# A change to a kernel

A Trainium2 kernel in raw Bass. Each change is traced through the code before it is run; then its result is given, and at the end why.

## The kernel

This version passes the check below. Parts that the changes do not touch are left out, as marked.

~~~python
from contextlib import ExitStack
import concourse.bass as bass
from concourse import mybir
ALU = mybir.AluOpType
ACT = mybir.ActivationFunctionType
AX_X = mybir.AxisListType.X
F32 = mybir.dt.float32
BF16 = mybir.dt.bfloat16
I32 = mybir.dt.int32
U8 = mybir.dt.uint8
P = 128
RING = 16
HALF = RING // 2
BIG = 1.0e38
LN_EPS = 1e-5
SM_EPS = 1e-16
def free(ap, dims, offset=0):
    return bass.AP(ap.tensor, ap.offset + offset, [list(ap.ap[0]), *[list(d) for d in dims]])
# ... lines 19 to 26 left out
):
    N, D = x.shape
    E = src.shape[0]
    RELS = emb_rel.shape[0]
    H = att_src.shape[0]
    NP = 125
    NB = N // NP
    assert NB * NP == N and D == 64
    C = -(-E // (P * RING)) * RING
    EP = P * C
# ... lines 37 to 39 left out
    TILES = -(-E // P)
    KP = -(-C // P) * P
    WN = 3
    WB = -(-NP // WN)
    NW = NB * WB
# ... lines 45 to 59 left out
    HD = H * D
    BANK = 512
    PERB = 4
    TW16 = 16
    NW16 = -(-N // TW16)
    K16 = -(-(TILES + NW16 - 1) // 8) * 8
    G16 = -(-K16 // P)
    CH = 8
    NCH = -(-TILES // CH)
    LT = NCH * CH
    SLOTS = 30
    assert LT == C and TW16 * H == P
    assert CH * (SLOTS - 2) - 1 >= NW16 + K16 - (TILES + NW16 - 1) + CH
    WIDE = 3 * N
    LOW = WIDE + 1
    LC = 512
    LG = 7
    LCHUNKS = EP // LC
# ... lines 78 to 80 left out
    assert LGROUPS * LG * LC == EP and MIX <= P
    def rows16(g):
        return min(P, K16 - g * P)
    ctx = ExitStack()
    with ctx:
        def sb(name, shape, dt=F32):
            return ctx.enter_context(nc.sbuf_tensor(name, shape, dt))
        def sem(name):
            return ctx.enter_context(nc.semaphore(name))
        def dram(name, shape, dt=F32):
            return nc.dram_tensor(name, shape, dt).ap()
        d_code = dram("d_code", (4, EP), U8)
        d_score = dram("d_score", (LCHUNKS, LC))
        d_dense = dram("d_dense", (EP, 3))
        d_pos = dram("d_pos", (OG, P), I32)
        d_blk = dram("d_blk", (NB, P, 2 * N))
        d_h3 = dram("d_h3", (N, D))
        d_stash = dram("d_stash", (NCH, P, CH * D))
        d_dst = dram("d_dst", (EP, 1))
        d_start = dram("d_start", (N, 1))
        d_wsum = dram("d_wsum", (EP, 1))
        d_tab = dram("d_tab", (3 * G16, P), I32)
        d_sum3 = dram("d_sum3", (EP, H))
# ... lines 104 to 110 stand in the diff
        ones = sb("ones", [P, P])
        ones_bf = ones.bitcast(BF16)
        tri = sb("tri", [NP, NP])
        iota_all = sb("iota_row", [P, max(KP, K16)])
# ... lines 115 to 117 left out
        zero_bf = sb("zero_bf", [P, BANK], BF16)
# ... lines 119 to 140 left out
        arena = sb("arena", [P, SLOTS * CH * D])
# ... lines 142 to 149 left out
        HT = arena[0:D, NB * D:NB * D + N].rearrange("p (b n) -> p b n", b=NB)
        at = NB * D + N
        look_t = arena[:, at:at + 4 * P].bitcast(BF16).rearrange("p (s m) -> p s m", s=2)
        CODES = 3 * LG * LC // 4
        at = 2 * CODES
# ... lines 155 to 162 left out
        big = sb("big", [P, NB * HD])
# ... lines 164 to 170 left out
        notst = over(P, C + 8)
        negst = over(P, C + 8)
        cf_sum = sb("cf_sum", [2 * H, P])
        cf_max = sb("cf_max", [2 * H, P])
        cb_sum = sb("cb_sum", [H, P])
        cb_max = sb("cb_max", [H, P])
# ... lines 177 to 192 left out
        qa = sb("qa", [P, K16 * H])
# ... lines 194 to 209 left out
        at = 12 * C
# ... lines 211 to 228 left out
        at = W + (W + 7 * CW + 1) // 2
# ... lines 230 to 252 left out
        TW = WG * P + 8
        rank_in = big[0:NP, 9 * TW:9 * TW + NW]
# ... lines 255 to 279 left out
        at = C * NB // 2
# ... lines 281 to 300 left out
        acc = big[:, 0:NB * HD]
        LAST_BASE = NB * HD - CH * D
        assert LAST_BASE + BANK == NB * HD and NW16 * D <= NB * HD
        base_at = vr_b[0:1, 0:K16 // CH].bitcast(I32)
        slot_at = gone[0:1, 0:K16].bitcast(I32)
        win_at = iota_all[0:1, 0:K16].bitcast(I32)
        marks = s_ring.rearrange("p (b s) m -> p b s m", b=2)
        eq_all = sb("eq16", [P, 2 * CH * TW16])
        eq16 = eq_all.rearrange("p (b s m) -> p b s m", b=2, s=CH)
        r16_f = eq_all[0:1, 0:NW16]
        TABS = 3 * G16
        need_at = bm_b[0:1, 0:K16 // CH].bitcast(I32)
        tab_c = eq_all[0:TABS, 0:P].bitcast(I32)
        tab_f = sb("tab_f", [P, TABS])
        SUMS = 4
        PG = 16
        W3 = H * C
        C2 = C // 2
        look_end = NB * D + N + 4 * P
        fa_half = [arena[:, look_end:look_end + C2 * H], arena[:, 0:C2 * H]]
        M_AT = HI_AT + C * NB // 4
        first_m, first_neg = qa[:, M_AT:M_AT + C], qa[:, M_AT + C:M_AT + 2 * C]
        last_m, last_neg = s_flat[:, 0:C], junk[:, 0:C]
        hT_post = qa[0:D, 0:NW16 * TW16]
        rep_at = NW16 * TW16
        REP = PG * TW16 * H
        self_rep = [qa[0:D, rep_at + j * REP:rep_at + (j + 1) * REP] for j in range(2)]
        assert W3 <= M_AT and M_AT + 2 * C <= qa.shape[1] and rep_at + 2 * REP <= qa.shape[1] and look_end + C2 * H <= AT0
        assert C2 * H <= NB * D + N and C <= RING * P
        NPG = -(-NW16 // PG)
        assert AT0 + 2 * PG * P <= SLOTS * CH * D
# ... lines 332 to 334 left out
        start_i = sb("start_i", [NP, NB], I32)
        last_i = sb("last_i", [NP, NB], I32)
        nfl = sb("nfl", [NP, 4, NB])
# ... lines 338 to 343 stand in the diff
        names = """consts preinc pads edges_in weights_in x_in vecs_in zero_ready fills_zero wtr wtr_sb vproj
            h_ready ht_psum ht_sb node_mm asd_sb codes_ready codes_out cnt_ready
            rows_in rows_tr rows_sb hist_s hist_used tri_in tri_done idx_ready
# ... lines 347 to 353 stand in the diff
            look_mm look_used look_sum blk_used ct_tr ct_sb ct_used
            rows_in_src srcf_ready lin_tr lin_sb dst_out start_out r16_in r16_tr k16_ready k16_tr k16_sb tab16_out
            rows16_in rows16_ready rows16_tr rows16_sb tabs_in h3_out stash_got0 stash_got1 stash_out0 stash_out1 chunk_ok
            places_ready chunk_in0 chunk_in1 chunk_in2 chunk_in3 acc_zero marks_ready step_mm step_added
            post_tr post_sb0 post_sb1 post_mm post_out
            code_in0 code_in1 lk_ready lk_hot lk_mm lk_prod lk_acc score_sb score_out score_in""".split()
        S = {n: sem(n) for n in names}
        def bank(j, parts, cols, at=0):
            return PS[0:parts, j * BANK + at:j * BANK + at + cols]
        def agg_psum():
            return free(PS[0:NP, 0:1], [[D, NB], [1, D]])
        def packed(t, w):
            return free(t[0:NP, 0, 0:1], [[w, NB], [1, w]])
        def col(buf, j, w):
            return free(buf[:, 0:1], [[w, C]], j)
# ... lines 369 to 371 left out
        al_rows = arena[:, SLOTS * CH * D - G16 * P * H:]
        PREFILL = (SLOTS * CH * D - G16 * P * H) // (CH * D)
        def al_cols(u):
            h, half = u // 2, u % 2
            first = half * PERB * P
            n = min(PERB * P, K16 - first)
            return free(qa[:, 0:1], [[H, n]], first * H + h), n
        def stash_turns(i):
            return i // 2 + 1
# ... lines 381 to 387 stand in the diff
        OV_BANK = 6
        block = ctx.enter_context(nc.Block())
        @block.sync
        def _(sp):
# ... lines 392 to 419 left out
            for j, v in enumerate((b_msg, b_upd, bias_att, b2, ln1_g, ln1_b, ln2_g, ln2_b)):
                sp.dma_start(vec[:, j, :], rows_on_all(v, P)).then_inc(S["vecs_in"], 16)
            sp.wait_ge(S["codes_ready"], 1)
            for j, t in enumerate(code_out):
                sp.dma_start(d_code[j].rearrange("(p c) -> p c", p=P), t).then_inc(S["codes_out"], 16)
            sp.dma_start(d_dense.rearrange("(p c) k -> p (c k)", p=P), big[:, 9 * C:12 * C]).then_inc(S["dense_out"], 16)
            sp.dma_start(d_dst.rearrange("(p c) k -> p (c k)", p=P), junk[:, 0:C]).then_inc(S["dst_out"], 16)
            sp.wait_ge(S["scan_ready"], 1)
            sp.dma_start(d_wsum.rearrange("(p c) k -> p (c k)", p=P), w_sum).then_inc(S["codes_out"], 16)
            def stash():
                for i in range(NCH):
                    h = i % 2
                    if i == FILL_AT + 2:
                        sp.wait_ge(S["fill_out"], 16 * NB * 2)
                        for j in range(2):
                            sp.dma_start(fa_half[j], d_fa3.rearrange("(p c) k -> p (c k)", p=P)[:, j * C2 * H:(j + 1) * C2 * H]).then_inc(S["fill_in"], 16)
# ... lines 436 to 442 stand in the diff
            sp.wait_ge(S["fill_out"], 16 * NB)
            sp.wait_ge(S["codes_out"], 16 * 5)
            sp.dma_start(fa0, d_fa0.rearrange("(p c) k -> p (c k)", p=P)).then_inc(S["fill_in"], 16)
            sp.wait_ge(S["alpha_ready"], 1)
            sp.dma_start(d_al0.rearrange("(p c) k -> p (c k)", p=P), qa[:, 0:C]).then_inc(S["alpha_out"], 16)
# ... lines 448 to 450 left out
            for b in range(BB):
                sp.dma_start(wide_in[:, b, :], d_blk[b, :, 0:N]).then_inc(S[f"blk_in{b}"], 16)
            with sp.Fori(0, (NB - 1) // BB - 1) as i:
                for b in range(BB):
                    sp.wait_ge(S["blk_used"], BB * i + (b + 1))
                    sp.dma_start(wide_in[:, b, :], d_blk[bass.ds(BB * i + (b + BB), 1), :, 0:N].rearrange("o p m -> p (o m)")).then_inc(S[f"blk_in{b}"], 16)
            sp.wait_ge(S["blk_used"], NB - BB)
            sp.dma_start(wide_in[:, 0, :], d_blk[NB - 1, :, 0:N]).then_inc(S["blk_in0"], 16)
            sp.wait_ge(S["blk_used"], NB)
            sp.wait_ge(S["ct_used"], 7 * (NB + 1))
            for t in range(2 * GROUPS * 3):
# ... lines 462 to 466 left out
                sp.dma_start(w_tile(j)[:, 0:nd, :], d_blk[PERB * g:PERB * g + nd, :, N + first * NP:N + first * NP + n].rearrange("b p m -> p b m")).then_inc(S[f"tile_in{j}"], 16)
            for j, v in enumerate((att_src, att_dst)):
# ... lines 469 to 472 left out
            sp.dma_start(d_h3.rearrange("(b p) f -> p b f", p=NP), Hn[:]).then_inc(S["h3_out"], 16)
            sp.wait_ge(S["ht_sb"], 3)
            sp.dma_start(d_hT, HT.rearrange("p b n -> p (b n)")).then_inc(S["ht_out"], 16)
# ... lines 476 to 485 stand in the diff
                if g >= 2:
                    sp.wait_ge(S["post_mul"], g - 1)
                n = (min(NW16, PG * (g + 1)) - PG * g) * TW16 * H
                sp.dma_start(self_rep[g % 2][:, 0:n], bass.AP(d_self.tensor, d_self.offset + g * REP, [[0, D], [1, n]])).then_inc(S[f"rep_in{g % 2}"], 16)
# ... lines 490 to 493 left out
        def _(pool):
# ... lines 495 to 501 left out
            nc.gpsimd.memset(zero_bf[:], 0.0)
            nc.gpsimd.memset(ones[:], 1.0)
            nc.gpsimd.memset(ident[:], 0.0)
# ... lines 505 to 507 left out
            nc.gpsimd.affine_select(out=ident[:], in_=ident[:], compare_op=ALU.not_equal, fill=1.0,
# ... lines 509 to 528 left out
            def tiles(table, first, end):
                for i in range(first, end):
                    h = i % 2
                    if i >= 2:
                        pool.wait_ge(S[f"stash_out{h}"], 16 * (stash_turns(i) - 1))
                    for s in range(CH):
                        pool.indirect_dma_start(ring[:, HALF * h + s, :], None, table,
                                                bass.IndirectOffsetOnAxis(ap=idx_lin[:, CH * i + s:CH * i + s + 1], axis=0)).then_inc(S[f"stash_got{h}"], 16)
            def node_rows(table, into, at):
                for b in range(NB):
                    pool.indirect_dma_start(into[:, b, :], None, table,
                                            bass.IndirectOffsetOnAxis(ap=at[:, b:b + 1], axis=0),
                                            bounds_check=EP - 1, oob_is_err=False).then_inc(S["nodes_in"], 16)
            def to_starts(table, vals, done):
                for b in range(NB):
                    pool.indirect_dma_start(table, bass.IndirectOffsetOnAxis(ap=start_i[:, b:b + 1], axis=0),
# ... lines 545 to 551 stand in the diff
            pool.wait_ge(S["k5_ready"], 1)
            pool.wait_ge(S["dense_out"], 16)
            for g in range(DG):
                pool.indirect_dma_start(drow[:, g * 3 * P:(g + 1) * 3 * P], None, d_dense,
                                        bass.IndirectOffsetOnAxis(ap=tk5_i[:, g:g + 1], axis=0)).then_inc(S["drows_in"], 16)
# ... lines 557 to 562 left out
            node_rows(d_wsum, free(norm[:, 0:1], [[1, NB], [1, 1]]), last_i)
# ... lines 564 to 569 left out
                pool.indirect_dma_start(dst16[0:n, g * P:(g + 1) * P], None, dst_rows,
                                        bass.IndirectOffsetOnAxis(ap=tk16_i[0:n, g:g + 1], axis=0)).then_inc(S["rows16_in"], 16)
            pool.wait_ge(S["h3_out"], 16)
            pool.wait_ge(S["lin_sb"], 1)
# ... lines 574 to 580 stand in the diff
            pool.wait_ge(S["alpha_out"], 16 * 2)
            alpha_rows = d_al3.rearrange("(t e) k -> t (e k)", e=P)
            for g in range(G16):
# ... lines 584 to 593 stand in the diff
                act.wait_ge(S["ln_var"], turn + 1)
                nc.scalar.activation(st[:, 2, :], st[:, 1, :], ACT.Sqrt).then_inc(S["ln_root"], 1)
            def turned(turn):
                act.wait_ge(S["ht_psum"], turn + 1)
# ... lines 598 to 603 left out
            def reload(c, need):
# ... lines 605 to 609 left out
                act.dma_start(arena[:, c % SLOTS * CH * D:(c % SLOTS + 1) * CH * D], d_stash[c]).then_inc(S[f"chunk_in{c % 4}"], 16)
# ... lines 611 to 615 left out
            act.dma_start(free(r16_f, [[1, NW16], [1, 1]]), bass.AP(d_start.tensor, d_start.offset, [[0, 1], [TW16, NW16], [1, 1]]), allow_slow_non_contiguous=True).then_inc(S["r16_in"], 16)
# ... lines 617 to 619 left out
            for g in range(LGROUPS):
                buf, done = codes[g % 2], S[f"code_in{g % 2}"]
                if g >= 2:
                    act.wait_ge(S["lk_prod"], LG * (g - 1))
                for j, q, first, n in ((0, 0, 0, NP), (1, 1, 0, TH), (2, 2, 0, 3 * NB), (3, 2, 3 * NB, 6)):
                    act.dma_start(buf[first:first + n, q, :], bass.AP(d_code.tensor, d_code.offset + j * EP + g * LG * LC, [[0, n], [1, LG * LC]])).then_inc(done, 16)
            act.wait_ge(S["lk_acc"], LCHUNKS)
            for g in range(2):
                n = min(P, LCHUNKS - P * g)
                nc.scalar.activation(score_sb[0:n, g, :], bank(5 + g, n, LC), ACT.Copy).then_inc(S["score_sb"], 1)
            act.wait_ge(S["score_sb"], 2)
# ... lines 631 to 637 stand in the diff
                act.wait_ge(S["drows_tr"], u + 1)
                n = min(PERB, 3 * DG - PERB * u) * P
                nc.scalar.activation(dcols[:, u * BANK:u * BANK + n], bank(u % 8, P, n), ACT.Copy).then_inc(S["drows_sb"], 1)
            act.wait_ge(S["kpos_sb"], 1)
# ... lines 642 to 644 left out
            act.wait_ge(S["exp_in"], 1)
            nc.scalar.activation(qa[:, 0:C], qa[:, 0:C], ACT.Exp).then_inc(S["exp_done"], 1)
            def part_out(i, c, u, p):
# ... lines 648 to 654 left out
                for q in range(3):
                    last = nc.scalar.activation(free(blk[:, 0:1], [[NP, NB], [WN, n], [1, WN]], q * N + p * QB * WN),
                                                free(PS[:, 0:1], [[1, NB], [BANK // 2, n], [NB, WN]], half * 3 * BANK + q * CW), ACT.Copy)
                if n < QB:
                    last = nc.scalar.activation(free(blk[:, 0:1], [[N, 3], [NP, NB], [1, WN - 1]], NP - WN + 1),
                                                free(PS[:, 0:1], [[CW, 3], [1, NB], [NB, WN - 1]], half * 3 * BANK + (QB - 1) * (BANK // 2) + NB), ACT.Copy)
                last.then_inc(S["share_sb"], 1)
            def store(i, c, u):
# ... lines 663 to 665 left out
                to = d_blk[b] if i is None else d_blk[bass.ds(2 * i + b, 1)].rearrange("o p m -> p (o m)")
                act.dma_start(to, wides[u][:, 0:2 * N]).then_inc(S[f"blk_out{u}"], 16)
            def agg_rows(i, n):
                act.wait_ge(S["agg_done"], n + 3 if i is None else 2 * i + (n + 3))
                to = agg_sb[:, n + 1, :] if i is None else agg_sb[:, bass.ds(2 * i + (n + 1), 1), :].rearrange("p a f -> p (a f)")
                nc.scalar.activation(to, bank(7, NP, D), ACT.Copy).then_inc(S["agg_out"], 1)
# ... lines 672 to 719 left out
            for u in range(G16 // PERB):
                n = min(PERB * P, K16 - PERB * P * u)
                last = nc.scalar.activation(dst16[:, u * BANK:u * BANK + n], bank(u, P, n), ACT.Copy)
# ... lines 723 to 730 left out
            act.wait_ge(S["look_sum"], LOOK_GROUPS + 1)
            act.wait_ge(S["tab16_out"], 16)
            act.dma_start(slot_at, d_tab[0:G16, :].rearrange("(o g) p -> o (g p)", o=1)[:, 0:K16]).then_inc(S["tabs_in"], 16)
# ... lines 734 to 749 stand in the diff
            for j in range(W3 // BANK, NB * HD // BANK):
                last = nc.scalar.activation(acc[:, j * BANK:(j + 1) * BANK], zero_bf[:], ACT.Copy)
            last.then_inc(S["acc_zero"], 1)
            act.wait_ge(S["ht_out"], 16)
            for c in range(PREFILL):
                reload(c, 0)
            for u in range(AL_UNITS):
                act.wait_ge(S["rows_tr"], u + 1)
                to, n = al_cols(u)
                nc.scalar.activation(to, bank(u % 8, P, n), ACT.Copy).then_inc(S["rows_sb"], 1)
            for c in range(PREFILL - 4, PREFILL):
                act.wait_ge(S[f"chunk_in{c % 4}"], chunk_count(c))
            for c in range(PREFILL):
                act.sem_inc(S["chunk_ok"], 1)
            for c in range(PREFILL, NCH):
# ... lines 765 to 770 stand in the diff
            n = N - PG * TW16 * (NPG - 1)
            act.wait_ge(S["post_mm"], NPG)
            nc.scalar.activation(free(HT[:, 0, 0:1], [[1, n]], PG * TW16 * (NPG - 1)), bank(4 + (NPG - 1) % 2, D, n), ACT.Copy).then_inc(S["post_out"], 1)
# ... lines 774 to 776 left out
            for j in range(-(-N // 500)):
                n = min(500, N - 500 * j)
# ... lines 779 to 782 left out
        def _(pe):
            def turn_nodes(turn):
                pe.wait_ge(S["h_ready"], turn + 1)
                for b in range(NB):
                    last = nc.tensor.transpose(bank(b // PERB, D, NP, (b % PERB) * P), Hn[:, b, :], ident[0:NP, 0:NP])
                last.then_inc(S["ht_psum"], 1)
                pe.wait_ge(S["ht_sb"], turn + 1)
            def zero_banks(first, n, parts=NP):
                for j in range(first, first + n):
                    nc.tensor.matmul(bank(j, parts, BANK), zero_bf[:, 0:parts], zero_bf[:], start=True, stop=True)
            pe.wait_ge(S["consts"], 1)
            pe.wait_ge(S["srcf_ready"], 1)
            for g in range(LT // P + 1):
                n = min(P, LT - g * P)
                tr = nc.tensor.transpose(bank(6 + g // PERB, P, n, g % PERB * P), srow_f[0:n, g * P:(g + 1) * P], ident[0:n, 0:n])
            tr.then_inc(S["lin_tr"], 1)
            pe.wait_ge(S["cnt_ready"], 1)
            nc.tensor.transpose(bank(4, 2 * H, P), chain_in[:, 0:2 * H], ident[:])
            nc.tensor.transpose(bank(4, H, P, P), chain_in[:, 2 * H:3 * H], ident[:]).then_inc(S["chain_tr"], 1)
            chains = [0]
            def chain(w, back=0):
                n = chains[0]
                pe.wait_ge(S["ends_ready"], n + 1)
                nc.tensor.transpose(bank(5, w, P), ends[:, 0:w], ident[:]).then_inc(S["ends_tr"], 1)
                pe.wait_ge(S["carry_in"], n + 1)
                nc.tensor.transpose(bank(6, P, w), carry_row[0:w, back:back + P], ident[0:w, 0:w]).then_inc(S["carry_tr"], 1)
# ... lines 809 to 815 left out
            nc.tensor.transpose(bank(5, D, D), wm[:], ident[0:D, 0:D]).then_inc(S["wtr"], 1)
# ... lines 817 to 841 left out
            pe.wait_ge(S["rank_in"], 1)
            for j in range(3):
                mm = nc.tensor.matmul(bank(j, P, NW // 3), ones[0:NP, :], rank_in[:, j * (NW // 3):(j + 1) * (NW // 3)], start=True, stop=True)
            mm.then_inc(S["r5_tr"], 1)
# ... lines 846 to 860 left out
            pe.wait_ge(S["k5_ready"], 1)
            for j in range(LCHUNKS):
# ... lines 863 to 865 left out
                if j == TABLES_AT:
                    pe.wait_ge(S["r16_in"], 16)
                    nc.tensor.matmul(bank(7, P, NW16), ones[0:1, :], r16_f, start=True, stop=True).then_inc(S["r16_tr"], 1)
                    pe.wait_ge(S["k16_ready"], 1)
                    nc.tensor.transpose(bank(4, TABS, P), tab_f[:], ident[:]).then_inc(S["k16_tr"], 1)
            look_sum_up(LCHUNKS - 1)
            pe.wait_ge(S["drows_in"], 16 * DG)
            pe.wait_ge(S["k5_ready"], 2)
            pe.wait_ge(S["score_sb"], 2)
            for u in range(D_UNITS):
                if u >= 8:
                    pe.wait_ge(S["drows_sb"], u - 7)
# ... lines 878 to 880 left out
                last.then_inc(S["drows_tr"], 1)
            pe.wait_ge(S["drows_sb"], D_UNITS)
            nc.tensor.transpose(bank(7, OG, P), k5[:, 5, WG:DG], ident[:]).then_inc(S["kpos_tr"], 1)
# ... lines 884 to 886 left out
            for g in range(DG):
                tr = nc.tensor.transpose(bank(g // PERB, P, P, g % PERB * P), arow[:, g * P:(g + 1) * P], ident[:])
            tr.then_inc(S["arows_tr"], 1)
# ... lines 890 to 945 left out
            def count_block(n, slot_no, i):
# ... lines 947 to 954 left out
                for g in range(7):
                    pe.wait_ge(S["ct_sb"], 7 * n + (g + 1))
                    for hi in range(PERB * g, min(PERB * g + PERB, NB)):
                        tr = nc.tensor.transpose(bank(4 + g % 4, NP, NP, (hi % PERB) * P),
                                                 blk_in[:, slot_no, hi * NP:(hi + 1) * NP], ident[0:NP, 0:NP])
                    tr.then_inc(S["ct_tr"], 1)
                    if g >= 2:
                        product(g - 2)
                nc.tensor.matmul(bank(7, 2, 2, 508), zero_bf[:, 0:2], zero_bf[:, 0:2], start=True, stop=True).then_inc(S["blk_used"], 1)
# ... lines 964 to 969 left out
            def turn_group(turn, g):
                pe.wait_ge(S["neigh_sb"], turn * GROUPS + g + 1)
                for b in range(PERB * g, min(PERB * g + PERB, NB)):
                    tr = nc.tensor.transpose(bank(0, NP, D, b * D), HT[:, b, :], ident[0:D, 0:D])
# ... lines 974 to 994 left out
            for g in range(G16):
                n = rows16(g)
                tr = nc.tensor.transpose(bank(g // PERB, P, n, g % PERB * P), dst16[0:n, g * P:(g + 1) * P], ident[0:n, 0:n])
            tr.then_inc(S["rows16_tr"], 1)
# ... lines 999 to 1006 left out
            def look_up(j, g):
                pe.wait_ge(S["look_t"], g + (1 + 2))
                pe.wait_ge(S["look_used"], g + 1)
                for s in range(CB):
                    for r in range(3):
                        mm = nc.tensor.matmul(bank(2 * j, P, HN, s * (BANK // 2)), look_t[0:NP, j, s * P:(s + 1) * P],
# ... lines 1013 to 1016 left out
                for j in range(2):
                    turn_hots(1 - j, 2 * i + (j + 1))
                    look_up(j, 2 * i + j)
# ... lines 1020 to 1029 stand in the diff
                    n = rows16(g)
                    tr = nc.tensor.transpose(bank(u % 8, P, n, g % PERB * P),
                                             free(al_rows[0:n, 0:1], [[H, P]], g * P * H + u // 2), ident[0:n, 0:n])
                tr.then_inc(S["rows_tr"], 1)
            pe.wait_ge(S["rows_sb"], AL_UNITS)
            pe.wait_ge(S["places_ready"], 1)
            for j in range(K16 // CH):
                pe.wait_ge(S["marks_ready"], j + 1)
                need = pe.value_load(need_at[:, j:j + 1], min_val=1, max_val=NCH)
                at = nc.values_load_multi_w_load_instructions(
                    slot_at[:, j * CH:(j + 1) * CH], engines=[mybir.EngineType.PE], min_val=0, max_val=(SLOTS * CH - 1) * D,
                    skip_runtime_bounds_check_because="a step's slot is a tile's number modulo the slots")[1]
                place = nc.values_load_multi_w_load_instructions(
                    win_at[:, j * CH:(j + 1) * CH], engines=[mybir.EngineType.PE], min_val=0, max_val=(CH - 1) * D,
                    skip_runtime_bounds_check_because="a window is at most one behind the window of the step before it")[1]
                if j >= SUMS:
                    pe.wait_ge(S["step_added"], j - SUMS + 1)
# ... lines 1047 to 1058 stand in the diff
                        tr = nc.tensor.transpose(bank(w % PG // PERB, D, P, w % PERB * P), acc[:, w * D:(w + 1) * D], ident[:])
                    tr.then_inc(S["post_tr"], 1)
                if g:
                    n = (min(NW16, PG * g) - PG * (g - 1)) * TW16
# ... lines 1063 to 1065 left out
                    for h in range(H):
                        mm = nc.tensor.matmul(bank(4 + (g - 1) % 2, D, n), watt[:, h * D:(h + 1) * D],
                                              free(arena[0:D, 0:1], [[P, n // TW16], [1, TW16]], AT0 + (g - 1) % 2 * PG * P + h * TW16),
# ... lines 1069 to 1071 left out
            for b in range(NB):
                tr = nc.tensor.transpose(bank(0, NP, D, b * D), HT[:, b, :], ident[0:D, 0:D])
            tr.then_inc(S["neigh_tr"], 1)
            turn_nodes(3)
            for j in range(-(-N // 500)):
                n = min(500, N - 500 * j)
# ... lines 1078 to 1084 left out
        def _(v):
            v_ = nc.vector
            done = [0]
            def go(ins, wait=True):
                done[0] += 1
                ins.then_inc(S["dve"], 1)
                if wait:
                    v.wait_ge(S["dve"], done[0])
            def mark(name):
                v.wait_ge(S["dve"], done[0])
                v.sem_inc(S[name], 1)
# ... lines 1096 to 1119 left out
            MAXOP, SUMOP, FILLOP = (ALU.add, ALU.max), (ALU.mult, ALU.add), (ALU.mult, ALU.max)
# ... lines 1121 to 1263 left out
            v.wait_ge(S["r5_tr"], 1)
            v.wait_ge(S["dense_out"], 16)
# ... lines 1266 to 1360 left out
            for j in range(LCHUNKS + 1):
                if j == TABLES_AT + 1:
                    window_tables()
                if j < LCHUNKS:
                    buf, o = codes[j // LG % 2], j % LG * LC
# ... lines 1366 to 1369 left out
                    v_.tensor_scalar(lk[0:TH, 1, j % 2, :], buf[0:TH, 1, o:o + LC], part_f[0:TH, 0:1], None, ALU.is_equal).then_inc(S["lk_hot"], 1)
                if j:
                    buf, o = codes[(j - 1) // LG % 2], (j - 1) % LG * LC
# ... lines 1373 to 1377 left out
            v.wait_ge(S["drows_in"], 16 * DG)
# ... lines 1379 to 1383 left out
            v.wait_ge(S["kpos_tr"], 1)
            go(v_.tensor_copy(pos_c[:], bank(7, OG, P)))
            mark("kpos_sb")
            def softmax0():
# ... lines 1388 to 1394 left out
                scan_one(q, b1, negst, cf_max, MAXOP, -BIG)
                scan_one(b1, b2, negst, cb_max, MAXOP, -BIG, 1)
                go(v_.tensor_tensor(q, q, b2, ALU.subtract))
                mark("exp_in")
                v.wait_ge(S["exp_done"], 1)
                scan_one(q, b1, notst, cf_sum, SUMOP, 0.0)
                scan_one(b1, b2, notst, cb_sum, FILLOP, 0.0, 1)
                go(v_.reciprocal(b0, b2))
                go(v_.tensor_tensor(q, q, b0, ALU.mult))
                mark("alpha_ready")
            def masks():
                for m, flags, back in ((first_m, notst[:, 0:C], 0), (last_m, notst[:, 1:C + 1], 1)):
                    go(v_.memset(m, 0.0))
                    at = heads(m, 0, 1, back)
                    go(v_.tensor_tensor_scan(at, heads(flags, 0, 1, back), at, 1.0, *FILLOP))
                go(v_.tensor_scalar(first_neg, first_m, 1.0, BIG, ALU.subtract, ALU.mult))
                go(v_.tensor_scalar(last_neg, last_m, 1.0, BIG, ALU.subtract, ALU.mult))
            def heads(t, j, w, back):
                if back:
                    return bass.AP(t.tensor, t.offset + j + (C - 1) * w, [list(t.ap[0]), [-w, C]])
                return free(t[:, 0:1], [[w, C]], j)
            def row_carry(buf, cf, ops, neutral, back, meanwhile=None):
                v.wait_ge(S["dve"], done[0])
                go(v_.tensor_copy(ends[:, 0:H], free(buf[:, 0:1], [[1, H]], 0 if back else (C - 1) * H)))
# ... lines 1419 to 1423 left out
                rim = P if back else 0
                go(v_.memset(carry_row[0:H, rim:rim + 1], neutral))
                def turned(t, first=0):
                    return bass.AP(t.tensor, t.offset + first + P - 1, [list(t.ap[0]), [-1, P]]) if back else t[:, first:first + P]
                go(v_.tensor_tensor_scan(turned(carry_row[0:H, :], 1 - back), turned(cf[0:H, :]), turned(bank(5, H, P)), neutral, *ops))
                mark("carry_in")
# ... lines 1430 to 1445 stand in the diff
                        go(v_.tensor_tensor_scan(free(sm[:, 0:1], [[H, C2]], h * C2 * H + j), notst[:, h * C2:(h + 1) * C2], free(fa_half[h][:, 0:1], [[H, C2]], j),
                                                 sm[:, (C2 - 1) * H + j:(C2 - 1) * H + j + 1] if h else 0.0, *SUMOP), False)
                    v.wait_ge(S["dve"], done[0])
# ... lines 1449 to 1476 stand in the diff
                    part = wa_tab[:, (2 * r + first) * DP:(2 * r + first + 1) * DP]
                    go(v_.tensor_copy(part, whole))
                    if r < 2:
                        go(v_.tensor_tensor(left, whole, part, ALU.subtract))
                    whole = left
            v.wait_ge(S["drows_sb"], D_UNITS)
            go(v_.tensor_copy(key_tab[:, 0:DP], d_lo))
            go(v_.tensor_scalar(key_tab[:, DP:2 * DP], d_c, -1.0, float(NP + 1), ALU.max, ALU.min))
# ... lines 1485 to 1502 left out
            def overflow(i, b, u):
# ... lines 1504 to 1506 left out
                with v.Fori(o0, o1) as k:
# ... lines 1508 to 1518 left out
                    for q in range(3):
                        to = blk[:, q, bass.ds(place, WN), :]
# ... lines 1521 to 1557 left out
            v.wait_ge(S["nodes_in"], 16 * NB)
# ... lines 1559 to 1581 left out
            go(v_.tensor_scalar(Hn[:], Hn[:], 0.0, None, ALU.max))
            mark("h_ready")
            v.wait_ge(S["node_mm"], 3)
            go(v_.tensor_copy(asd[:], bank(7, NP, 2 * H * NB).rearrange("p (b k) -> p b k", b=NB)))
# ... lines 1586 to 1592 stand in the diff
            go(v_.tensor_copy(src_left.rearrange("p (h g) -> p h g", h=H), free(asd[:, 0, 0:1], [[1, H], [2 * H, NB]])))
            for r in range(3):
                part = src_parts[:, r * HN:(r + 1) * HN]
                go(v_.tensor_copy(part, src_left))
                if r < 2:
                    go(v_.tensor_tensor(src_left, src_left, part, ALU.subtract))
# ... lines 1599 to 1604 left out
            def pick(j, g):
                v.wait_ge(S["look_mm"], g + (1 + 2))
                v.wait_ge(S["look_sum"], g + 1)
                v_.tensor_tensor(picked.rearrange("p (s h k) -> p s h k", s=CB, h=H),
                                 free(PS[:, 0:1], [[BANK // 2, CB], [NB, H], [1, NB]], 2 * j * BANK),
                                 hi_look[:, bass.ds(CB * g, CB), :, :], ALU.mult).then_inc(S["look_used"], 1)
            def sum_up(g):
                v.wait_ge(S["look_used"], g + (1 + 2))
                v_.tensor_reduce(qa[:, bass.ds(CB * H * g, CB * H)], picked.rearrange("p (s k) -> p s k", k=NB),
# ... lines 1614 to 1628 left out
            v.wait_ge(S["tabs_in"], 48)
            v.wait_ge(S["acc_zero"], 1)
            def step_marks(j):
# ... lines 1632 to 1634 left out
                go(v_.tensor_tensor(eq, free(iota_bf[:, 0:1], [[0, CH], [1, TW16]]),
                                    free(dst16[:, 0:1], [[1, CH], [0, TW16]], j * CH), ALU.is_equal))
                go(v_.tensor_tensor(marks[:, j % 2].rearrange("p s (h d) -> p s h d", h=H),
                                    free(eq_all[:, 0:1], [[TW16, CH], [0, H], [1, TW16]], j % 2 * CH * TW16),
                                    free(qa[:, 0:1], [[H, CH], [1, H], [0, TW16]], j * CH * H), ALU.mult))
                mark("marks_ready")
            go(v_.tensor_scalar(base_at, free(win_at, [[CH, K16 // CH]]), float(LAST_BASE), None, ALU.min))
            go(v_.tensor_tensor(win_at.rearrange("p (j s) -> p j s", s=CH), win_at.rearrange("p (j s) -> p j s", s=CH),
                                free(base_at, [[1, K16 // CH], [0, CH]]), ALU.subtract))
            mark("places_ready")
            step_marks(0)
# ... lines 1646 to 1658 stand in the diff
                if g == 0:
                    v.wait_ge(S["hT_in"], 16)
                if g >= 2:
                    v.wait_ge(S["post_mm"], g - 1)
                go(v_.tensor_tensor(sums_t.rearrange("p (w h t) -> p w h t", w=nw, h=H),
                                    free(self_rep[g % 2][:, 0:1], [[TW16 * H, nw], [1, H], [H, TW16]]),
                                    free(hT_post[:, 0:1], [[TW16, nw], [0, H], [1, TW16]], PG * TW16 * g), ALU.mult))
                mark("post_mul")
                v.wait_ge(S["post_tr"], g + 1)
                go(v_.tensor_tensor(sums_t, sums_t, PS[0:D, 0:nw * P], ALU.add))
# ... lines 1669 to 1703 left out
~~~

## The check

Each version is built for the chip and then run in the instruction-level simulator with its race detector on. The run must end, and the outputs must be finite and agree with the reference within bounds. A version can fail by a data race, a semaphore race, a deadlock, NaN or inf, wrong values, a read of memory that it has not written, or a refusal by the build. The simulator fills memory that was never written with NaN and refuses most reads of bytes that still belong to an earlier tile. The race detector takes semaphore waits and drains, with what follows from them, as order. Queue order serves between TensorE's matmuls and transposes, except in the row-tile case below; on another engine it does not order a compute instruction's write after an earlier compute instruction's read, whatever the distance. It also counts as data races, when nothing orders them, two engines on one PSUM bank and 32-partition quadrant, reads included; two matmuls from different row tiles of one tiling mode into one bank and quadrant; and two Pool instructions in which different Q7 cores both read or both write the same 16 partitions, the cores being counted from each operand's start partition. A wait on an engine's compute instruction covers its earlier compute instructions. Most reads of SBUF or PSUM bytes last written under another tensor's name are refused, padding included.

## Change 1, to the kernel above

~~~diff
--- before.py
+++ after.py
@@ -104,7 +104,8 @@
         d_self = dram("d_self", (NW16 * TW16, H))
         d_hT = dram("d_hT", (D, N))
         d_fa0 = dram("d_fa0", (EP, 1))
-        d_fa3, d_fb3 = dram("d_fa3", (EP, H)), dram("d_fb3", (EP, H))
+        d_fa3, d_max3 = dram("d_fa3", (EP, H)), dram("d_max3", (EP, H))
+        d_esc = dram("d_esc", (NW16 * TW16, H))
         d_al0, d_al3 = dram("d_al0", (EP, 1)), dram("d_al3", (EP, H))
         PS = ctx.enter_context(nc.psum_tensor("PS", [P, 8 * BANK], F32))
         ident = sb("ident", [P, P])
@@ -338,6 +339,11 @@
         asd = sb("asd", [NP, NB, 2 * H])
         nmx = sb("nmx", [NP, NB, H])
         nself = sb("nself", [NP, NB, H])
+        nsum = sb("nsum", [NP, NB, H])
+        WH = NW16 // 2
+        esc_w = asd[0:WH, :, :].rearrange("p b k -> p (b k)")[:, 0:2 * P]
+        esc = eq_all[:, 0:NW16]
+        assert 2 * WH == NW16 and 2 * P <= NB * 2 * H and NW16 <= 2 * CH * TW16
         ends = sb("ends", [P, 2 * H])
         carry_row = sb("carry_row", [2 * H, P + 1])
         carry = sb("carry", [P, 2 * H])
@@ -347,7 +353,7 @@
             ends_ready ends_tr carry_in carry_tr chain_tr scan_ready scan_out
             nodes_in fill_out fill_in alpha_ready alpha_out tab_ready dve
             ln_var ln_root x_done out_done watt_in wasd_ready ff1 ff1_sb exp_in
-            exp_done nmx_ready own_out self_in self_out ht_out hT_in rep_in0 rep_in1 post_mul dense_out rank_in r5_tr k5_ready drows_in drows_tr drows_sb kpos_tr kpos_sb
+            exp_done nmx_ready max_out self_out esc_tr ht_out hT_in rep_in0 rep_in1 post_mul dense_out rank_in r5_tr k5_ready drows_in drows_tr drows_sb kpos_tr kpos_sb
             pos_out pos_in dense_ready hot_ready one_ready part_done share_sb blk_out0 blk_out1 agg_done agg_out arows_in arows_tr
             blk_ready ov_hot ov_ready ov_mm ov_used r5_row r5_col
             blk_in0 blk_in1 blk_in2 tile_in0 tile_in1 tile_in2 tile_used neigh_sb neigh_tr look_hot look_tr look_t
@@ -381,7 +387,9 @@
         def chunk_count(c):
             return 16 * (c // 4 + 1)
         assert NCH % 2 == 0
-        FILL_AT, LOOK_AT, ROWS_AT = 24, 40, 58
+        FILL_AT, LOOK_AT, ROWS_AT, NODES_AT = 24, 40, 50, 84
+        NODE_STEP = K16 // CH - 7
+        assert NCH - 2 <= NODE_STEP
         def of_part(i, c, m=1):
             return m * c if i is None else 2 * PARTS * m * i + m * c
         assert QB * BANK // 2 <= 3 * BANK and 3 * CW <= BANK // 2
@@ -436,7 +444,7 @@
                     sp.wait_ge(S[f"stash_got{h}"], CH * 16 * stash_turns(i))
                     sp.dma_start(d_stash[i], ring[:, HALF * h:HALF * (h + 1), :].rearrange("p s f -> p (s f)")).then_inc(S[f"stash_out{h}"], 16)
             sp.wait_ge(S["zero_ready"], 1)
-            for d in (d_fa0, d_fa3, d_fb3):
+            for d in (d_fa0, d_fa3):
                 flat = d.rearrange("e k -> (e k)")
                 for j in range(d.shape[1]):
                     sp.dma_start(flat[j * EP:(j + 1) * EP].rearrange("(p c) -> p c", p=P), zrow[:]).then_inc(S["fills_zero"], 16)
@@ -476,10 +484,9 @@
             pad = zero_bf[0:NW16 * TW16 - N, 0:2 * H].bitcast(F32)
             sp.dma_start(d_self[N:NW16 * TW16, :], pad).then_inc(S["self_out"], 16)
             sp.wait_ge(S["ht_out"], 16)
+            sp.dma_start(d_esc[N:NW16 * TW16, :], pad).then_inc(S["self_out"], 16)
             stash()
-            sp.wait_ge(S["nodes_in"], 16 * NB * 2)
-            sp.dma_start(d_self[0:N, :].rearrange("(b p) k -> p b k", p=NP), packed(nmx, H)).then_inc(S["self_out"], 16)
-            sp.wait_ge(S["self_out"], 32)
+            sp.wait_ge(S["self_out"], 64)
             sp.wait_ge(S["marks_ready"], K16 // CH)
             sp.dma_start(hT_post[:, 0:N], d_hT).then_inc(S["hT_in"], 16)
             for g in range(NPG):
@@ -545,7 +552,7 @@
                                             vals(b), None,
                                             bounds_check=EP - 1, oob_is_err=False).then_inc(S[done], 16)
             pool.wait_ge(S["idx_ready"], 1)
-            pool.wait_ge(S["fills_zero"], 16 * (1 + 2 * H))
+            pool.wait_ge(S["fills_zero"], 16 * (1 + H))
             for b in range(NB):
                 pool.indirect_dma_start(d_fa0, bass.IndirectOffsetOnAxis(ap=start_i[:, b:b + 1], axis=0), nfl[:, 1, b:b + 1], None,
                                         bounds_check=EP - 1, oob_is_err=False).then_inc(S["fill_out"], 16)
@@ -574,7 +581,6 @@
             tiles(d_h3, 0, FILL_AT)
             pool.wait_ge(S["asd_sb"], 1)
             to_starts(d_fa3, lambda b: asd[:, b, H:2 * H], "fill_out")
-            to_starts(d_fb3, lambda b: packed(nself, H)[:, b, :], "own_out")
             tiles(d_h3, FILL_AT, LOOK_AT)
             pool.wait_ge(S["look_sum"], LOOK_GROUPS + 1)
             tiles(d_h3, LOOK_AT, ROWS_AT)
@@ -584,10 +590,13 @@
                 n = rows16(g)
                 pool.indirect_dma_start(al_rows[0:n, g * P * H:(g + 1) * P * H], None, alpha_rows,
                                         bass.IndirectOffsetOnAxis(ap=tk16_i[0:n, g:g + 1], axis=0)).then_inc(S["rows_in"], 16)
-            tiles(d_h3, ROWS_AT, NCH)
+            tiles(d_h3, ROWS_AT, NODES_AT)
             pool.wait_ge(S["nmx_ready"], 1)
+            pool.wait_ge(S["max_out"], 16)
+            node_rows(d_max3, packed(nmx, H), last_i)
             pool.wait_ge(S["scan_out"], 16)
-            node_rows(d_sum3, packed(nmx, H), start_i)
+            node_rows(d_sum3, packed(nsum, H), last_i)
+            tiles(d_h3, NODES_AT, NCH)
         @block.scalar
         def _(act):
             def root(turn):
@@ -631,7 +640,7 @@
             for g in range(2):
                 n = min(P, LCHUNKS - P * g)
                 act.dma_start(d_score[g * P:g * P + n, :], score_sb[0:n, g, :]).then_inc(S["score_out"], 16)
-            act.wait_ge(S["fills_zero"], 16 * (1 + 2 * H))
+            act.wait_ge(S["fills_zero"], 16 * (1 + H))
             act.wait_ge(S["score_out"], 32)
             act.dma_start(qa[:, 0:C], d_score.rearrange("j m -> (j m)").rearrange("(p c) -> p c", p=P)).then_inc(S["score_in"], 16)
             for u in range(D_UNITS):
@@ -734,16 +743,14 @@
             act.dma_start(win_at, d_tab[G16:2 * G16, :].rearrange("(o g) p -> o (g p)", o=1)[:, 0:K16]).then_inc(S["tabs_in"], 16)
             act.dma_start(free(need_at, [[1, K16 // CH], [1, 1]]), bass.AP(d_tab.tensor, d_tab.offset + 2 * G16 * P + CH - 1, [[0, 1], [CH, K16 // CH], [1, 1]]),
                           allow_slow_non_contiguous=True).then_inc(S["tabs_in"], 16)
-            act.wait_ge(S["own_out"], 16 * NB)
-            act.dma_start(big[:, W3:2 * W3], d_fb3.rearrange("(p c) k -> p (c k)", p=P)).then_inc(S["self_in"], 16)
             act.wait_ge(S["exp_in"], 2)
-            nc.scalar.activation(qa[:, 0:W3], qa[:, 0:W3], ACT.Exp)
-            act.wait_ge(S["exp_in"], 3)
-            nc.scalar.activation(big[:, W3:2 * W3], big[:, W3:2 * W3], ACT.Exp).then_inc(S["exp_done"], 1)
-            act.wait_ge(S["alpha_ready"], 2)
+            act.dma_start(d_max3.rearrange("(p c) k -> p (c k)", p=P), big[:, 0:W3]).then_inc(S["max_out"], 16)
+            nc.scalar.activation(qa[:, 0:W3], qa[:, 0:W3], ACT.Exp).then_inc(S["exp_done"], 1)
+            act.wait_ge(S["exp_done"], 2)
             act.dma_start(d_al3.rearrange("(p c) k -> p (c k)", p=P), qa[:, 0:W3]).then_inc(S["alpha_out"], 16)
             act.wait_ge(S["scan_ready"], 2)
             act.dma_start(d_sum3.rearrange("(p c) k -> p (c k)", p=P), big[:, W3:2 * W3]).then_inc(S["scan_out"], 16)
+            act.wait_ge(S["max_out"], 16)
             for j in range(W3 // BANK):
                 nc.scalar.activation(acc[:, j * BANK:(j + 1) * BANK], zero_bf[:], ACT.Copy)
             act.wait_ge(S["scan_out"], 16)
@@ -765,6 +772,18 @@
                 reload(c, c - 2)
                 act.wait_ge(S[f"chunk_in{c % 4}"], chunk_count(c))
                 act.sem_inc(S["chunk_ok"], 1)
+            act.wait_ge(S["exp_in"], 3)
+            nc.scalar.activation(packed(nmx, NB * H)[:, 0, :], packed(nmx, NB * H)[:, 0, :], ACT.Exp)
+            nc.scalar.activation(packed(nself, NB * H)[:, 0, :], packed(nself, NB * H)[:, 0, :], ACT.Exp).then_inc(S["exp_done"], 1)
+            act.wait_ge(S["alpha_ready"], 2)
+            for d, t in ((d_self, nself), (d_esc, nmx)):
+                act.dma_start(d[0:N, :].rearrange("(b p) k -> p b k", p=NP), packed(t, H)).then_inc(S["self_out"], 16)
+            act.wait_ge(S["self_out"], 64)
+            act.dma_start(esc_w.rearrange("p (g k) -> p g k", g=2), d_esc.rearrange("(g w t) h -> w g (t h)", g=2, t=TW16)).then_inc(S["tabs_in"], 16)
+            act.wait_ge(S["tabs_in"], 64)
+            for g, t in enumerate((nsum, nmx)):
+                ins = nc.scalar.copy(packed(t, NB * H)[0:WH, 0, 0:P].rearrange("p (h t) -> p h t", h=H), free(esc_w[:, 0:1], [[1, H], [H, TW16]], g * P))
+            ins.then_inc(S["exp_done"], 1)
             for g in range(NPG - 1):
                 act.wait_ge(S["post_mm"], g + 1)
                 nc.scalar.activation(free(HT[:, 0, 0:1], [[1, PG * TW16]], PG * TW16 * g), bank(4 + g % 2, D, PG * TW16), ACT.Copy).then_inc(S["post_sb0"], 1)
@@ -1020,10 +1039,12 @@
             turn_hots(1, LOOK_GROUPS - 1)
             look_up(0, LOOK_GROUPS - 2)
             look_up(1, LOOK_GROUPS - 1)
-            for back in (0, 0, 1, 0, 1):
+            for back in (0, 0, 1, 0):
                 chain(H, back)
             pe.wait_ge(S["rows_in"], 16 * G16)
             for u in range(AL_UNITS):
+                if u == 5:
+                    pe.wait_ge(S["scan_ready"], 2)
                 if u >= 8:
                     pe.wait_ge(S["rows_sb"], u - 7)
                 for g in range(u % 2 * PERB, min(u % 2 * PERB + PERB, G16)):
@@ -1047,12 +1068,18 @@
                 pe.wait_ge(S["chunk_ok"], need)
                 nc.tensor.matmul(bank(j % SUMS, P, BANK), zero_bf[:, 0:P], zero_bf[:], start=True, stop=True)
                 for s in range(CH):
+                    if s % 3 == 1:
+                        nc.tensor.matmul(bank(7, P, BANK), zero_bf[:, 0:P], zero_bf[:], start=True, stop=True)
                     mm = nc.tensor.matmul(PS[:, bass.ds(place[s] + j % SUMS * BANK, D)], marks[:, j % 2, s, :], arena[:, bass.ds(at[s], D)],
                                           start=False, stop=False, skip_group_check=True)
                 mm.then_inc(S["step_mm"], 1)
-            pe.wait_ge(S["step_added"], K16 // CH)
+            pe.wait_ge(S["exp_done"], 4)
+            for g, t in enumerate((nsum, nmx)):
+                tr = nc.tensor.transpose(bank(6, P, WH, g * WH), packed(t, NB * H)[0:WH, 0, 0:P], ident[0:WH, 0:WH])
+            tr.then_inc(S["esc_tr"], 1)
             for g in range(NPG + 1):
                 if g < NPG:
+                    pe.wait_ge(S["step_added"], K16 // CH + g + 1)
                     if g:
                         pe.wait_ge(S["post_sb1"], g)
                     for w in range(PG * g, min(NW16, PG * (g + 1))):
@@ -1430,16 +1457,15 @@
                 v.wait_ge(S["carry_tr"], n + 1)
                 go(v_.tensor_copy(carry[:, 0:H], bank(6, P, H)))
                 chains[0] += 1
-            def scan_heads(buf, flags, cf, ops, neutral, mask, fix, back=0):
+            def scan_heads(buf, vals, flags, cf, ops, neutral, mask, fix, back=0):
                 for j in range(H):
-                    at = heads(buf, j, H, back)
-                    go(v_.tensor_tensor_scan(at, heads(flags, 0, 1, back), at, neutral, *ops), False)
+                    go(v_.tensor_tensor_scan(heads(buf, j, H, back), heads(flags, 0, 1, back), heads(vals, j, H, back), neutral, *ops), False)
                 row_carry(buf, cf, ops, neutral, back)
                 for j in range(H):
                     go(v_.scalar_tensor_tensor(col(buf, j, H), mask, carry[:, j:j + 1], col(buf, j, H), *fix), False)
                 v.wait_ge(S["dve"], done[0])
             def softmax3(slope):
-                q, sm, own = qa[:, 0:W3], big[:, 0:W3], big[:, W3:2 * W3]
+                q, sm, total = qa[:, 0:W3], big[:, 0:W3], big[:, W3:2 * W3]
                 v.wait_ge(S["fill_in"], 16 * 3)
                 for h in range(2):
                     for j in range(H):
@@ -1449,28 +1475,33 @@
                 row_carry(sm, cf_sum, SUMOP, 0.0, 0, lambda: v_.tensor_tensor(q, q, sm, ALU.add))
                 for j in range(H):
                     go(v_.scalar_tensor_tensor(col(q, j, H), first_m, carry[:, j:j + 1], col(q, j, H), ALU.mult, ALU.add), False)
-                v.wait_ge(S["self_in"], 16)
-                go(v_.scalar_tensor_tensor(own.rearrange("p (c k) -> p c k", k=H), free(notst[:, 0:1], [[1, C], [0, H]]), -BIG,
-                                           own.rearrange("p (c k) -> p c k", k=H), ALU.mult, ALU.add))
+                v.wait_ge(S["dve"], done[0])
                 go(v_.scalar_tensor_tensor(q, q, slope, q, ALU.mult, ALU.max))
-                go(v_.tensor_tensor(sm, q, own, ALU.max))
-                scan_heads(sm, negst[:, 0:C], cf_max, MAXOP, -BIG, first_neg, MAXOP)
-                scan_heads(sm, negst[:, 1:C + 1], cb_max, MAXOP, -BIG, last_neg, MAXOP, 1)
+                scan_heads(sm, q, negst[:, 0:C], cf_max, MAXOP, -BIG, first_neg, MAXOP)
+                scan_heads(sm, sm, negst[:, 1:C + 1], cb_max, MAXOP, -BIG, last_neg, MAXOP, 1)
+                go(v_.tensor_copy(first_neg, notst[:, 0:C]))
                 go(v_.tensor_tensor(q, q, sm, ALU.subtract))
                 mark("exp_in")
-                go(v_.tensor_tensor(own, own, sm, ALU.subtract))
-                go(v_.tensor_scalar(own, own, -200.0, None, ALU.max))
+                v.wait_ge(S["exp_done"], 2)
+                scan_heads(total, q, first_neg, cf_sum, SUMOP, 0.0, first_m, SUMOP)
+                mark("scan_ready")
+            def node_terms():
+                top, shift = free(asd[:, 0, 0:1], [[1, NB * H]]), free(asd[:, 0, 0:1], [[1, NB * H]], NB * H)
+                found, own, total = (free(t[:, 0, 0:1], [[1, NB * H]]) for t in (nmx, nself, nsum))
+                v.wait_ge(S["nodes_in"], 16 * NB * 3)
+                go(v_.tensor_tensor(top, found, own, ALU.max))
+                for t in (found, own):
+                    go(v_.tensor_tensor(shift, t, top, ALU.subtract))
+                    go(v_.tensor_scalar(t, shift, -200.0, None, ALU.max))
                 mark("exp_in")
-                v.wait_ge(S["exp_done"], 2)
-                go(v_.tensor_tensor(sm, q, own, ALU.add))
-                scan_heads(sm, notst[:, 0:C], cf_sum, SUMOP, 0.0, first_m, SUMOP)
-                scan_heads(sm, notst[:, 1:C + 1], cb_sum, FILLOP, 0.0, last_m, FILLOP, 1)
-                go(v_.tensor_scalar(sm, sm, SM_EPS, float(H), ALU.add, ALU.mult))
-                go(v_.reciprocal(sm, sm))
-                go(v_.tensor_tensor(q, q, sm, ALU.mult))
+                v.wait_ge(S["exp_done"], 3)
+                go(v_.tensor_tensor(total, total, found, ALU.mult))
+                go(v_.tensor_tensor(total, total, own, ALU.add))
+                go(v_.tensor_scalar(total, total, SM_EPS, float(H), ALU.add, ALU.mult))
+                go(v_.reciprocal(top, total))
+                for t in (found, own):
+                    go(v_.tensor_tensor(t, t, top, ALU.mult))
                 mark("alpha_ready")
-                go(v_.tensor_tensor(own, own, sm, ALU.mult))
-                mark("scan_ready")
             softmax0()
             def split(first, left, whole):
                 for r in range(3):
@@ -1586,7 +1617,8 @@
             go(v_.tensor_tensor(packed(nself, H), asd[:, :, 0:H], asd[:, :, H:2 * H], ALU.add))
             go(v_.scalar_tensor_tensor(packed(nself, H), packed(nself, H), 0.2, packed(nself, H), ALU.mult, ALU.max))
             mark("asd_sb")
-            go(v_.memset(nmx[:], 1.0 / H))
+            go(v_.memset(nmx[:], -BIG))
+            go(v_.memset(nsum[:], 0.0))
             mark("nmx_ready")
             go(v_.tensor_copy(iota_look.rearrange("p (c s) -> p c s", s=CB), free(iota_row[:, 0:1], [[1, W], [0, CB]])))
             go(v_.tensor_copy(ident_bf, ident[:]))
@@ -1646,13 +1678,25 @@
             for j in range(K16 // CH):
                 if j + 1 < K16 // CH:
                     step_marks(j + 1)
+                if j == NODE_STEP:
+                    node_terms()
                 base = v.value_load(base_at[:, j:j + 1], min_val=0, max_val=LAST_BASE)
                 v.wait_ge(S["step_mm"], j + 1)
                 if j:
                     v.wait_ge(S["step_added"], j)
                 v_.tensor_tensor(acc[:, bass.ds(base, BANK)], acc[:, bass.ds(base, BANK)], bank(j % SUMS, P, BANK), ALU.add).then_inc(S["step_added"], 1)
             v.wait_ge(S["step_added"], K16 // CH)
+            v.wait_ge(S["esc_tr"], 1)
+            go(v_.tensor_copy(esc, bank(6, P, NW16)))
+            def scale_sums(g):
+                nw = min(NW16, PG * (g + 1)) - PG * g
+                to = acc[:, PG * D * g:PG * D * g + nw * D].rearrange("p (w f) -> p w f", f=D)
+                go(v_.tensor_tensor(to, to, free(esc[:, 0:1], [[1, nw], [0, D]], PG * g), ALU.mult))
+                mark("step_added")
+            scale_sums(0)
             for g in range(NPG):
+                if g + 1 < NPG:
+                    scale_sums(g + 1)
                 nw = min(NW16, PG * (g + 1)) - PG * g
                 sums_t = arena[0:D, AT0 + g % 2 * PG * P:AT0 + g % 2 * PG * P + nw * P]
                 v.wait_ge(S[f"rep_in{g % 2}"], 16 * (g // 2 + 1))
~~~

### Trace

1. Hunks in order.
   - d_fb3 becomes d_max3, and d_esc is new.
   - nsum is a new SBUF tensor. esc_w is a view of asd, and esc is a view of eq_all.
   - Semaphores own_out and self_in go; max_out and esc_tr arrive.
   - ROWS_AT goes from 58 to 50, with NODES_AT = 84 and NODE_STEP new.
   - SP zeroes two tables instead of three, adds a d_esc pad, and drops the nmx store.
   - Pool drops the d_fb3 scatter and gathers d_max3 into nmx and d_sum3 into nsum.
   - ACT stores maxima and unnormalised exps, then does the node exps, stores, reload and copies after the chunk loop.
   - PE runs four chains instead of five, waits at u == 5, writes bank 7 with zero matmuls, and transposes into bank 6.
   - DVE rewrites softmax3 and adds node_terms and scale_sums.

2. Sizes. H = 8. LGROUPS·7·512 = 128·C and C a multiple of 16 make C a multiple of 112. Two score groups and `G16//PERB` covering K16 point to C = 784, so NCH = 98. The seven count groups and the block loop are consistent with NB = 25, N = 3125, NW16 = 196, and K16 is about 984. Then WH = 98, 2P = 256 <= 400, and 196 <= 256. NODE_STEP = 123 - 7 = 116 >= 96. The asserts hold with these. nsum adds 800 bytes per partition; the total cannot be formed from the printed lines.

3. Chain count. row_carry is called for the first sum (back 0), max forward (0), max back (1) and total (0). PE has `(0, 0, 1, 0)`, so each ends_ready and carry_in has its partner.

4. Counters.
   - fills_zero: one ones-column plus d_fa0's 1 and d_fa3's 8 transfers is consistent with 16·(1+H), and both printed waits use that.
   - exp_in: 1 in softmax0, 2 in softmax3, 3 in node_terms.
   - exp_done: 1, 2 (edges), 3 (nodes), 4 (copies). PE waits for 4.
   - self_out: two SP pads and two ACT stores make 64, so a wait for 64 needs every increment.
   - tabs_in: the fourth load follows alpha_ready 2, which DVE marks after its own wait for 48, so 48 cannot be met by the wrong transfer.
   - nodes_in: NB earlier, then 2·NB, total 48·NB.

5. Can early row gathering overwrite what softmax3 still reads? alpha_out now follows exp_done 2 rather than the end of softmax. After that mark DVE in softmax3 reads q, first_neg and first_m (all in qa), plus total (in big), cf_sum, carry and PSUM banks 5 and 6. `go(v_.tensor_copy(first_neg, notst[:, 0:C]))` moves the flags out of the overlay before exp_in, so the gather into al_rows cannot touch them. first_neg has finished its role as a mask by then.

6. Does ACT refill qa while DVE scans it? The al_cols copies come later in ACT's program than `act.wait_ge(S["scan_ready"], 2)`, which is marked after the total scan. The al3 store from qa is complete because rows_tr follows rows_in, which follows alpha_out 32.

7. PSUM at the row transposes. For u = 0..4 banks 0..4 are written. DVE may still be reading bank 6 (the last carry). Bank 5 was consumed before carry_in, which chain() awaits. The wait at u == 5 stands before banks 5 and 6 are written.

8. big. sm is read by the d_max3 store; ACT waits max_out 16 before zeroing columns 0 to 12·512 = 6144, below W3 = 6272. The remaining columns wait for scan_out. The total scan writes every column of big[:, W3:2*W3] before any read: eight heads with stride 8 over C. The old own load is gone with its readers.

9. Deadlock around NODE_STEP. DVE stops at j = 116 with 116 steps added, needing Pool's gathers and exp_done 3. Pool's gathers sit after tile 84 and need max_out and scan_out, both issued before ACT's prefill. ACT reaches the node exps after reload(97, 95). reload's own wait is left out, but a step count of 95 is below 116, which is what the assert expresses. PE's step 116 needs step_added 113. After the exps ACT needs alpha_ready 2, given by DVE without further ACT work. No cycle is visible. SP's stash needs only Pool's gathers; its self_out wait comes after it.

10. asd reuse. The last asynchronous reader is the d_fa3 scatter. SP waits fill_out 16·NB·2 before loading fa_half, and softmax3 waits fill_in 48, so node_terms may overwrite asd. top covers 0..199 and shift 200..399, the whole row. esc_w is loaded after alpha_ready 2, once top is no longer read.

11. nmx and nsum. Both are set by memset before nmx_ready, so out-of-range indices leave -BIG and 0. Their stores finish under self_out 64 before the copies overwrite nmx; nsum's last DVE read is before alpha_ready. The two copies write rows 0..97, columns 0..127. The increment on the second covers the first.

12. `packed(t, NB * H)` names a nominal range far past a row of 200, but `[:, 0, :]` keeps columns 0..199, and `[0:WH, 0, 0:P]` 0..127. The accessed bytes are inside; the parent view itself is never an operand.

13. Values. An edge weight is exp(q - edge max). The node gives found = exp(max - top), own = exp(self - top), total = sum·found + own, then eps and H as before. A forward sum read at last_i is the complete segment sum, with row carries added through first_m. For an empty node found is exp(-200), about zero, and own is 1. Everything stays finite: -1e38 minus a small score does not overflow.

14. Layout of the scale. The load puts (t h) on row w, and the copy's steps [1,H],[H,16] turn it into (h t). Transposed, partition h·16+t and column g·98+w match acc, whose partitions come from marks "(h d)". scale_sums broadcasts over 64 features; the last group has 196 - 192 = 4 windows.

15. The zero matmuls in bank 7: do they clear running sums? The Trainium skill's PSUM page limits a first_mm clear to its own 2 KiB bank and written quadrants, and the sums live in banks 0..3. ACT's last read of bank 7 is under rows_sb AL_UNITS, awaited by PE. Bank 6 likewise; esc_tr then orders DVE's read.

16. Final loop. step_added reaches 123, then one per scale_sums; group g waits 123+g+1. DVE marks g+1 before it waits post_tr for g, and disjoint acc columns are written meanwhile. At g = 12, 136 is reached by the thirteenth mark. eq_all is rewritten after its last use by step_marks, on the same engine with waits between.

17. Weighing. No fault follows from the printed lines. The riskiest access is the gather and transposes overlapping the still-running total scan; the flag copy, ACT's scan_ready wait and PE's wait at u == 5 close it. What remains open is the hidden reload wait, the overlay of notst and the SBUF total. The forecast is a pass.

Verdict before the run: it passes the check (chance of passing: 80 in 100).

### Result

The version passed the check. It also gave the right result on a Trainium2 chip.

## Why change 1 passed

A near version deadlocked:

~~~text
DeadlockException: Deadlock detected!
simulate(): machine quiescent with 9 timeline(s) still parked — deadlock:
  Core 0: ACT waits for DVE, DVE waits for PE, PE waits for ACT.
  The program has branches, so an instruction said to be still to come may never run.
  Core 0: ACT is stuck at I-4732 (Activation, kernel.py:777): exp_in (Sem150) is 2 and must be >= 3. DVE I-32085 (EventSemaphore, just before kernel.py:1500) would add 1, but comes 11 instructions after I-32060, where DVE is stuck.
[cut]
~~~

From that version to this one:

~~~diff
--- before.py
+++ after.py
@@ -389,6 +389,6 @@
         assert NCH % 2 == 0
         FILL_AT, LOOK_AT, ROWS_AT, NODES_AT = 24, 40, 50, 84
-        EXP_AT, NODE_STEP = 92, K16 // CH - 7
-        assert EXP_AT - 2 < NODE_STEP
+        NODE_STEP = K16 // CH - 7
+        assert NCH - 2 <= NODE_STEP
         def of_part(i, c, m=1):
             return m * c if i is None else 2 * PARTS * m * i + m * c
@@ -773,14 +773,12 @@
                 act.wait_ge(S[f"chunk_in{c % 4}"], chunk_count(c))
                 act.sem_inc(S["chunk_ok"], 1)
-                if c == EXP_AT:
-                    act.wait_ge(S["exp_in"], 3)
-                    nc.scalar.activation(packed(nmx, NB * H)[:, 0, :], packed(nmx, NB * H)[:, 0, :], ACT.Exp)
-                    nc.scalar.activation(packed(nself, NB * H)[:, 0, :], packed(nself, NB * H)[:, 0, :], ACT.Exp).then_inc(S["exp_done"], 1)
-                    act.wait_ge(S["alpha_ready"], 2)
-                    for d, t in ((d_self, nself), (d_esc, nmx)):
-                        act.dma_start(d[0:N, :].rearrange("(b p) k -> p b k", p=NP), packed(t, H)).then_inc(S["self_out"], 16)
-                if c == EXP_AT + 3:
-                    act.wait_ge(S["self_out"], 64)
-                    act.dma_start(esc_w.rearrange("p (g k) -> p g k", g=2), d_esc.rearrange("(g w t) h -> w g (t h)", g=2, t=TW16)).then_inc(S["tabs_in"], 16)
+            act.wait_ge(S["exp_in"], 3)
+            nc.scalar.activation(packed(nmx, NB * H)[:, 0, :], packed(nmx, NB * H)[:, 0, :], ACT.Exp)
+            nc.scalar.activation(packed(nself, NB * H)[:, 0, :], packed(nself, NB * H)[:, 0, :], ACT.Exp).then_inc(S["exp_done"], 1)
+            act.wait_ge(S["alpha_ready"], 2)
+            for d, t in ((d_self, nself), (d_esc, nmx)):
+                act.dma_start(d[0:N, :].rearrange("(b p) k -> p b k", p=NP), packed(t, H)).then_inc(S["self_out"], 16)
+            act.wait_ge(S["self_out"], 64)
+            act.dma_start(esc_w.rearrange("p (g k) -> p g k", g=2), d_esc.rearrange("(g w t) h -> w g (t h)", g=2, t=TW16)).then_inc(S["tabs_in"], 16)
             act.wait_ge(S["tabs_in"], 64)
             for g, t in enumerate((nsum, nmx)):
~~~

The easiest place to break is the ring ACT, DVE, PE around `act.wait_ge(S["exp_in"], 3)`. DVE marks that value in `node_terms()`, called at `j == NODE_STEP` (116 if K16 is 984, which is inferred), so DVE must first add steps 0 to 115. Each step waits on PE, and PE waits on ACT through `pe.wait_ge(S["chunk_ok"], need)`.

Here the ACT wait stands after the chunk loop, so every chunk is already released. The remaining direction is guarded by `assert NCH - 2 <= NODE_STEP`: the last `reload(c, c - 2)` asks for 95 if NCH is 98, at most 116. How `reload` waits is left out.

The near version waited inside the loop at `c == EXP_AT`, 92, with 93 chunks released. Its assert compared only `EXP_AT - 2` with NODE_STEP, and ignored chunks that steps before NODE_STEP need. A step below NODE_STEP likely needed a later chunk. The message gives the same ring: ACT holds at `exp_in` 2 of 3, DVE waits for PE, PE for ACT. That PE stands at `chunk_ok` and DVE at `step_mm` is likely; the message names neither wait.

The rule comes from the code and the message: an engine must not wait, before its own releases, on work that needs them.

The trace in hindsight. The forecast was right. Step 9 decided it: ACT reaches the node exps only after the last reload, and 95 is below 116. It left PE's `chunk_ok` wait unnamed, which is the link that closed the ring in the near version, and step 17 ranked another access as riskiest. Step 4 is false where it counts a ones-column in `fills_zero`: none is printed, and d_fa0's 1 and d_fa3's 8 transfers alone make 1+H = 9. Step 9 says that the stash needs only Pool's gathers, but `stash()` also waits `fill_out`, which Pool's scatters raise; that closes no ring. Step 11 speaks of stores of nmx and nsum, but the two stores counted in `self_out` read nself and nmx; nsum is not stored. None of the three changes the forecast. Steps 2 and 9 rest on inferred sizes and on the left-out body of `reload`; step 5 rests on the left-out overlay of `notst`. The pass settles for the simulator the three doubts left in step 17: the reload wait, the overlay and the SBUF total. The chip run was also right.

To carry over. When a wait for another engine is placed in or after a loop that releases buffers, check that everything the awaited work consumes is released before that wait, as well as that the loop's own waits are met before the awaited work.
